# Group-normalized multi-head attention followed by a second gamma-scaled self-attention layer

A Trainium2 kernel in raw Bass, and a series of changes to it. Each change is traced through the code, then its result is given.

For each of eight batches the kernel normalizes the input, projects it to q, k and v, runs eight-head attention, adds the output projection to the input and feeds the result to a second, single-head attention layer. Plans made at build time list what each of 72 slots issues in the steps prologue, first, steady, last and epilogue; the second layer of one batch runs inside the step of the next. The tensor engine fills three rotating banks of `work` plus the score and product banks. The scalar engine does exponentials and copies, the vector engine maxima, hi/lo splits and normalization, gpsimd most of the adds for the denominators, and the sync queue most DMAs. Engines are ordered by counted semaphores, such as `s_w` for filled banks, `s_wa` and `s_wd` for used ones, and `s_stack` for the copies into the q and k stacks.

## The inputs

The reference program's inputs, by name, type and shape:

~~~text
x: float32 [8, 256, 32, 32]
L0_conv_gn_w: float32 [256]
L0_conv_gn_b: float32 [256]
L0_conv_qkv_w: float32 [768, 256]
L0_conv_qkv_b: float32 [768]
L0_conv_proj_w: float32 [256, 256]
L0_conv_proj_b: float32 [256]
L1_conv_Wq: float32 [32, 256]
L1_conv_Wk: float32 [32, 256]
L1_conv_Wv: float32 [256, 256]
L1_conv_gamma: float32 [1]
~~~

## The kernel

This version passes the check below. Parts that the changes do not touch are left out, as marked.

~~~python
from contextlib import ExitStack
import concourse.bass as bass
from concourse import mybir
F32 = mybir.dt.float32
F32R = mybir.dt.float32r
I32 = mybir.dt.int32
ACT = mybir.ActivationFunctionType
ALU = mybir.AluOpType
AX = mybir.AxisListType
P = 128
B, C, T = 8, 256, 1024
KT = C // P
HEADS, CH = 8, 32
GROUPS = 2
GH = HEADS // GROUPS
HALF = T // 2
SB = T // P
QUARTER = T // 4
EPS = 1e-5
NEWTON = 3
SCALE = float(CH) ** -0.25
HI_HI_LO = 3 * CH
ROWS = HI_HI_LO + 2
L0_UNITS, L1_UNITS = 64, 8
SLOTS = L0_UNITS + L1_UNITS
STACK_DMAS = 6 * GH
PRING = 6
L1_AT = 48
PIECES, PIECES1 = 4, 2
PIECE = HALF // PIECES
def spread(plan, start, end, entries):
    for i, e in enumerate(entries):
        plan[start + i * (end - start) // len(entries)].append(e)
def max_entries(g, c):
    return [("M", g, c, j, tb, h) for j in range(GH) for tb in range(4) for h in range(2)] + [("MC", g, c), ("T", g, c)]
def plan_of(kind):
# ... lines 37 to 40 left out
    qk = [[("QK", t, g, n) if n < 2 else ("HL", t, g) for t in range(2) for n in range(3)] for g in range(GROUPS)]
    early = 16
    def sums(g, c, at):
        plan[at].append(("SUM", g, c))
        for p in range(PIECES):
            plan[at + 1 + p].append(("R", g, c, p))
    def sums1():
        for c in range(4):
            at = L1_AT + 4 + 2 * c
            plan[at].append(("SUM1", c))
            for p in range(PIECES1):
                plan[at + 1 + p].append(("R1", c, p))
    if kind == "prologue":
        plan[0] = [("BN", 0), ("BN", 1), ("AGG",), ("G1",), ("G2",), ("NORM",), ("H", 0), ("H", 1)]
        plan[1] = qk[0]
        plan[2] = [("VT", 0, q) for q in range(2)] + [("PB",)]
        plan[3] = chunk[0, 0][:-1]
        plan[4] = chunk[0, 1][:8]
        plan[5] = chunk[0, 0][-1:] + qk[1]
        plan[6] = chunk[0, 1][8:early]
        return plan
    if kind != "first":
        plan[0] += [("A", 3, 0), ("A", 3, 1)]
    if kind == "epilogue":
        sums(1, 1, 2)
        spread(plan, 7, 8, [("P", m, n) for n in range(2) for m in range(KT)])
        spread(plan, 8, 9, [("QK1", n) for n in range(2)] + [("VT1", q) for q in range(4)])
        spread(plan, 9, 10, maxima1)
        sums1()
        return plan
    if before:
        sums(1, 1, 2)
        spread(plan, 7, 13, [("P", m, n) for n in range(2) for m in range(KT)] + [("QK1", n) for n in range(2)])
        spread(plan, 28, 29, [("VT1", 0)])
        spread(plan, 33, 47, [("VT1", q) for q in range(1, 4)])
    spread(plan, 3, 7, [("VT", 1, q) for q in range(2)])
    if after:
        for at, e in ((10, ("BN", 0)), (12, ("BN", 1)), (14, ("AGG",)), (15, ("G1",)), (16, ("G2",)), (17, ("NORM",)),
                      (19, ("H", 0)), (20, ("H", 1))):
            plan[at].append(e)
        spread(plan, 24, 36, [e for e in qk[0] if e[0] == "QK"])
        spread(plan, 34, 38, [("HL", t, 0) for t in range(2)])
        spread(plan, 58, 64, qk[1][:3])
        spread(plan, 64, 70, qk[1][3:])
# ... lines 85 to 103 left out
NO_BANK = ("MC", "MC1", "BN", "AGG", "NORM", "H", "HL", "A", "R", "R1")
SCALAR_USES = ("QK", "VT", "VT1", "SUM", "SUM1")
def attention(nc, x, qkv_wT, qkv_b, gn_w, gn_b, proj_wT, proj_b, wqT, wkT, wvT, gamma, ident_in, gavg_in, out):
# ... lines 107 to 116 left out
    def w_base(kind, b, user="w"):
        n = size[user]
        if kind == "prologue":
            return 0
        if kind == "first":
            return n["prologue"]
        steady = n["prologue"] + n["first"] - n["steady"]
        if kind == "epilogue":
            return steady + n["steady"] * (B - 1) + n["last"]
        return n["steady"] * b + steady
    with ExitStack() as ctx:
        def sb(name, shape, dt=F32):
            return ctx.enter_context(nc.sbuf_tensor(name, shape, dt))
        def sem(name):
            return ctx.enter_context(nc.semaphore(name))
# ... lines 132 to 182 left out
        st = ctx.enter_context(nc.psum_tensor("st", [P, 2, T], F32))
        work = ctx.enter_context(nc.psum_tensor("work", [P, 3, HALF], F32))
        pv = ctx.enter_context(nc.psum_tensor("pv", [P, HALF], F32))
        s_norm_const = sem("s_norm_const")
        s_const = sem("s_const")
        s_ones = sem("s_ones")
        s_x = sem("s_x")
        s_y = sem("s_y")
        s_stats = sem("s_stats")
        s_rsqrt = sem("s_rsqrt")
        s_h = sem("s_h")
        s_w = sem("s_w")
        s_wd = sem("s_wd")
        s_wa = sem("s_wa")
        s_part = sem("s_part")
        s_scaled = sem("s_scaled")
        s_hi = sem("s_hi")
        s_hi1 = sem("s_hi1")
        s_stack = [sem(f"s_stack{g}") for g in range(GROUPS)]
        s_stack1 = sem("s_l1_stack")
        s_mc = [[sem(f"s_mc{g}{c}") for c in range(2)] for g in range(GROUPS)]
        s_mhi = [[sem(f"s_mhi{g}{c}") for c in range(2)] for g in range(GROUPS)]
        s_mrow = [[sem(f"s_mrow{g}{c}") for c in range(2)] for g in range(GROUPS)]
        s_mc1 = sem("s_mc1")
        s_mhi1 = sem("s_mhi1")
        s_mrow1 = sem("s_mrow1")
        s_st0 = sem("s_st0")
        s_st1 = sem("s_st1")
        s_exp0 = sem("s_exp0")
        s_exp1 = sem("s_exp1")
        s_pv0 = sem("s_pv0")
        s_pv1 = sem("s_pv1")
# ... lines 215 to 227 left out
        L1_CHUNK = L1_AT // 16
        def wait_used(eng, e, kind, b):
            if e[0] in SCALAR_USES:
                eng.wait_ge(s_wa, w_base(kind, b, "a") + turn[kind][e])
            else:
                eng.wait_ge(s_wd, w_base(kind, b, "d") + turn[kind][e])
        def unit_use(n):
            if L1_AT <= n < L1_AT + L1_UNITS:
                return 1, n - L1_AT
            return 0, (n if n < L1_AT else n - L1_UNITS)
        def wait_unit_done(eng, sem0, sem1, n, b):
            layer, i = unit_use(n)
            if layer:
                eng.wait_ge(sem1, L1_UNITS * (b - 1) + i + 1)
            else:
                eng.wait_ge(sem0, L0_UNITS * b + i + 1)
        def wait_added(eng, i, b):
            ci, blk, pair = i // 16, i % 16 // 2, i % 2
            if blk == SB - 1:
                eng.wait_ge(s_addv, 8 * b + 2 * ci + pair + 1)
            else:
                eng.wait_ge(s_add0, ADDS0 * b + 12 * ci + 2 * (max(blk, 1) - 1) + pair + 1)
        def last_slot(ci):
            return 16 * ci + 15 + (L1_UNITS if ci >= L1_CHUNK else 0)
        def slots_of(kind):
            if kind == "prologue":
                return []
            if kind == "epilogue":
                return list(range(L1_AT, L1_AT + L1_UNITS))
            return [n for n in range(SLOTS) if kind != "first" or not L1_AT <= n < L1_AT + L1_UNITS]
        def stack_rows(eng, g, t):
            stack = (qs, ks)[t][g]
            hi, lo = part_hi[:, t, :].bitcast(F32), part_lo[:, t, :]
            for r, src in enumerate((hi, hi, lo) if t == 0 else (hi, lo, hi)):
                for j in range(GH):
                    eng.dma_start(stack[CH * r:CH * (r + 1), j, :].bitcast(F32),
                                  src[CH * j:CH * (j + 1), :]).then_inc(s_stack[g], 16)
        def run_steps(eng, step):
            step("prologue", -1)
            step("first", 0)
            with eng.Fori(1, B - 1) as b:
                step("steady", b)
            step("last", B - 1)
            step("epilogue", B)
        block = ctx.enter_context(nc.Block())
        @block.sync
        def _(sp):
            for k in range(KT):
                sp.dma_start(xa[:, k, :], x_v[0, :, k, :]).then_inc(s_x, 16)
            for dst, src in ((gavg[:, :], gavg_in), (gnw[:, :], gn_w), (gnb[:, :], gn_b), (qkvb[:, :], qkv_b)):
                sp.dma_start(dst, src).then_inc(s_norm_const, 16)
            for dst, src in ((wqkv[:, :, :], qkv_wT.rearrange("(k p) o -> p k o", p=P)),
                             (ident[:, :], ident_in),
# ... lines 281 to 284 left out
                             (projb[:, :], proj_b), (gam[:, :], gamma)):
                sp.dma_start(dst, src).then_inc(s_const, 16)
            for c in range(4):
                sp.sem_inc(s_out[c], 16)
            def max_rows(g, c, kind, b):
                wait_used(sp, ("T", g, c), kind, b)
                for part in range(2):
                    r = HI_HI_LO + part
                    for j in range(GH):
                        dst = qs[g][r:r + 1, j, c * HALF:(c + 1) * HALF].bitcast(F32).rearrange("o (t x) -> o t x", x=P)
                        sp.dma_start(dst, mrow[g][c][4 * j:4 * j + 4, part, :].bitcast(F32)).then_inc(s_mrow[g][c], 16)
            def step(kind, b):
                if kind == "prologue":
                    sp.wait_ge(s_part, 1)
                    stack_rows(sp, 0, 0)
                    max_rows(0, 0, kind, b)
                    return
                if kind != "epilogue":
                    sp.wait_ge(s_wd, w_base(kind, b, "d"))
                    sp.wait_ge(s_part, 4 * b + 4)
                    for t in range(2):
                        stack_rows(sp, 1, t)
                if kind in ("first", "steady"):
                    sp.wait_ge(s_h, KT * (b + 1))
                    for k in range(KT):
                        sp.dma_start(xa[:, k, :], x_v[b + 1, :, k, :]).then_inc(s_x, 16)
                if kind == "first":
                    sp.dma_start(y[:, :, :], x_v[0]).then_inc(s_y, 16)
                if kind != "epilogue":
                    max_rows(0, 1, kind, b)
                if kind == "epilogue" or kind == "last" or kind == "steady":
                    wait_used(sp, ("QK1", 1), kind, b)
                    hi, lo = h[:, 0, :], h[:, 1, :]
                    for stack, p0, rows in ((qs1, 0, (hi, hi, lo)), (ks1, CH, (hi, lo, hi))):
                        for r, src in enumerate(rows):
                            sp.dma_start(stack[CH * r:CH * (r + 1), :].bitcast(F32), src[p0:p0 + CH, :]).then_inc(s_stack1, 16)
                if kind != "epilogue":
                    max_rows(1, 0, kind, b)
                if kind in ("first", "steady"):
                    sp.wait_ge(s_part, 4 * b + 6)
                    for t in range(2):
                        stack_rows(sp, 0, t)
                if kind != "first":
                    wait_used(sp, ("T1",), kind, b)
                    for part in range(2):
                        r = HI_HI_LO + part
                        dst = qs1[r:r + 1, :].bitcast(F32).rearrange("o (t x) -> o t x", x=P)
                        sp.dma_start(dst, mrow1[:, part, :].bitcast(F32)).then_inc(s_mrow1, 16)
                if kind != "epilogue":
                    max_rows(1, 1, kind, b)
                if kind != "first":
                    for c in range(4):
                        sp.wait_ge(s_done1, 4 * PIECES1 * (b - 1) + PIECES1 * (c + 1))
                        sp.dma_start(out_v[b - 1, :, :, c * QUARTER:(c + 1) * QUARTER],
                                     raw1[:, c, :, :]).then_inc(s_out[c], 16)
                if kind in ("steady", "last"):
                    sp.dma_start(y[:, :, :], x_v[b]).then_inc(s_y, 16)
                if kind in ("first", "steady"):
                    max_rows(0, 0, kind, b)
            run_steps(sp, step)
            for c in range(4):
                sp.wait_ge(s_out[c], 16 * (B + 1))
        @block.tensor
        def _(pe):
# ... lines 349 to 377 left out
            def product_l0(n, b):
                _, i = unit_use(n)
                g, blk = i // 32, i % 16 // 2
                wait_unit_done(pe, s_exp0, s_exp1, n, b)
                for j in range(GH):
                    last = mm(pv[CH * j:CH * (j + 1), :], vt[:, blk, g * P + CH * j:g * P + CH * (j + 1)],
                              probs[:, (n - 1 + j // 2) % PRING, (j % 2) * HALF:(j % 2 + 1) * HALF],
                              start=(blk == 0), stop=(blk == SB - 1), tile_position=(0, CH * j))
                last.then_inc(s_pv0, 1)
            def pv_free(ci, kind, b):
                if ci == L1_CHUNK and kind != "first":
                    pe.wait_ge(s_copy1, 4 * b)
                elif ci > 0 or kind != "first":
                    pe.wait_ge(s_copy0, 4 * b + ci)
            def product_l1(n, kind, b, between):
                _, i = unit_use(n)
                wait_unit_done(pe, s_exp0, s_exp1, n, b)
                if i == 0:
                    pe.wait_ge(s_copy0, 4 * B if kind == "epilogue" else 4 * b + L1_CHUNK)
                elif i % 2 == 0:
                    pe.wait_ge(s_copy1, 4 * (b - 1) + i // 2)
# ... lines 399 to 408 left out
            def fill_bank(e, kind, b):
# ... lines 410 to 417 left out
                if what == "M":
                    _, g, c, j, tb, half = e
                    if (j, tb, half) == (0, 0, 0) and c == 0:
                        pe.wait_ge(s_stack[g], 16 * STACK_DMAS * (b + (2 if g == 0 else 1)))
                    t0 = c * HALF + tb * P
                    last = mm(bank, qs[g][0:HI_HI_LO, j, t0:t0 + P], ks[g][0:HI_HI_LO, j, half * HALF:(half + 1) * HALF],
# ... lines 424 to 430 left out
                elif what == "T":
                    _, g, c = e
                    pe.wait_ge(s_mc[g][c], b + (2 if (g, c) == (0, 0) else 1))
                    last = nc.tensor.transpose(bank[0:16, 0:P], mcol[:, :], ident[:, :])
                elif what == "T1":
                    pe.wait_ge(s_mc1, b)
                    last = nc.tensor.transpose(bank[0:SB, 0:P], mcol1[:, :], ident[:, :])
                elif what == "SUM":
                    _, g, c = e
                    n_acc = (4 * (b - 1) if (g, c) == (1, 1) else 4 * b) + 2 * g + c + 1
                    pe.wait_ge(s_addv, 2 * n_acc)
                    for j in range(GH):
                        last = mm(bank[CH * j:CH * (j + 1), :], ones[:, 0:CH],
                                  acc[:, c, j // 2, (j % 2) * HALF:(j % 2 + 1) * HALF], start=True, stop=True,
                                  tile_position=(0, CH * j))
                elif what == "SUM1":
                    pe.wait_ge(s_add1, ADDS1 * (b - 1) + 3 * (e[1] + 1))
                    last = mm(bank[:, 0:QUARTER], ones[:, :], acc1[:, 0:QUARTER], start=True, stop=True)
                elif what == "P":
                    _, m, n = e
                    if (m, n) == (0, 0):
                        pe.wait_ge(s_norm, 4 * PIECES * b)
                    for k in range(KT):
                        last = mm(bank, wproj[:, k, m * P:(m + 1) * P], attn[:, k, n * HALF:(n + 1) * HALF],
                                  start=(k == 0), stop=(k == KT - 1))
                elif what == "QK1":
                    n = e[1]
                    wait_used(pe, ("P", KT - 1, n), kind, b)
                    for k in range(KT):
                        last = mm(bank[0:2 * CH, :], wqk1[:, k, :], y[:, k, n * HALF:(n + 1) * HALF],
                                  start=(k == 0), stop=(k == KT - 1))
                elif what == "VT1":
                    for s in range(2):
                        blk = 2 * e[1] + s
# ... lines 465 to 480 left out
                elif what == "QK":
                    _, t, g, n = e
                    if (t, g, n) == (0, 0, 0):
                        pe.wait_ge(s_h, KT * (b + 2))
                        if kind == "prologue":
                            pe.wait_ge(s_const, 16 * 8)
                            pe.wait_ge(s_ones, 4)
                    col = t * C + g * P
                    for k in range(KT):
# ... lines 490 to 499 left out
            def step(kind, b):
                units = slots_of(kind)
                for n, entries in enumerate(plans[kind]):
                    entries = [e for e in entries if e[0] not in NO_BANK]
                    if n in units:
                        scores_by_key(n, kind, b)
                    if L1_AT + 2 <= n < L1_AT + 2 + L1_UNITS and n - 2 in units:
                        if n == L1_AT + 2:
                            wait_used(pe, ("VT1", 3), kind, b)
                        product_l1(n - 2, kind, b, entries)
                        continue
                    for e in entries:
                        fill_bank(e, kind, b)
                    if n == 1 and kind not in ("prologue", "first"):
                        product_l0(SLOTS - 1, b - 1)
                    elif n % 2 and n - 3 in units and unit_use(n - 2)[0] == 0:
                        ci = unit_use(n - 2)[1] // 16
                        if unit_use(n - 2)[1] % 16 == 1:
                            pv_free(ci, kind, b)
                            if ci == 2:
                                wait_used(pe, ("VT", 1, 1), kind, b)
                            elif ci == 0 and kind == "first":
                                wait_used(pe, ("VT", 0, 1), "prologue", b - 1)
                        product_l0(n - 2, b)
            run_steps(pe, step)
        @block.scalar
        def _(act):
            def exponentials(n, kind, b):
                layer, i = unit_use(n)
                if layer:
                    act.wait_ge(s_st1, L1_UNITS * (b - 1) + i + 1)
                else:
                    act.wait_ge(s_st0, L0_UNITS * b + i + 1)
                prev = n - PRING
                if kind == "first" and L1_AT <= prev < L1_AT + L1_UNITS:
                    prev -= -(-(prev - L1_AT + 1) // PRING) * PRING
                if kind == "epilogue" and n < L1_AT + PRING:
                    act.wait_ge(s_pv0, 32 * B)
                    act.wait_ge(s_addv, 8 * B)
                elif prev >= 0:
                    pl, pi = unit_use(prev)
                    if pl:
                        act.wait_ge(s_pv1, L1_UNITS * (b - 1) + pi + 1)
                        act.wait_ge(s_add1, ADDS1 * (b - 1) + 3 * (pi // 2) + 1)
                    else:
                        act.wait_ge(s_pv0, 32 * b + pi // 2 + 1)
                        wait_added(act, pi, b)
                elif kind != "first":
                    act.wait_ge(s_pv0, 32 * b + 1 + prev // 2)
                    wait_added(act, L0_UNITS + prev, b - 1)
                nc.scalar.activation(probs[:, n % PRING, :], st[:, n % 2, :], ACT.Exp).then_inc(s_exp1 if layer else s_exp0, 1)
            def use_bank(e, kind, b):
                i = place[kind][e]
                bank = work[:, i % 3, :]
                if e[0] == "QK" and e[3] == 0:
                    if kind == "prologue" and e == ("QK", 0, 0, 0):
                        act.wait_ge(s_scaled, 1)
                    if e[1] == 0 and e[2] == 1:
                        act.wait_ge(s_stack[0], 16 * STACK_DMAS * (b + 2))
                    elif e[1] == 0 and kind != "prologue":
                        act.wait_ge(s_stack[1], 16 * STACK_DMAS * (b + 1))
                elif e == ("VT", 1, 0) and kind != "first":
                    act.wait_ge(s_pv0, 32 * b)
                elif e[0] == "SUM":
                    n = (4 * (b - 1) if e[1:] == (1, 1) else 4 * b) + 2 * e[1] + e[2]
                    if kind != "first" or e[1:] != (0, 0):
                        act.wait_ge(s_norm, PIECES * n)
                elif e[0] == "SUM1":
                    if e[1] >= 2:
                        act.wait_ge(s_done1, PIECES1 * (4 * (b - 1) + e[1] - 1))
                act.wait_ge(s_w, w_base(kind, b) + i + 1)
                if e[0] == "SUM":
                    last = nc.scalar.copy(rec[:, :], bank)
                elif e[0] == "SUM1":
                    last = nc.scalar.copy(rec1[:, e[1] % 2, :], bank[:, 0:QUARTER])
                elif e[0] == "QK":
                    _, t, g, n = e
                    last = nc.scalar.activation(part_lo[:, t, n * HALF:(n + 1) * HALF], bank, ACT.Identity,
                                                bias=qkbs[:, 2 * t + g:2 * t + g + 1], scale=SCALE)
                elif e[0] == "VT":
                    _, g, q = e
                    last = nc.scalar.copy(vt[:, 4 * q:4 * q + 4, g * P:(g + 1) * P], bank.rearrange("p (s c) -> p s c", s=4))
                else:
                    last = nc.scalar.copy(vt1[:, 2 * e[1]:2 * e[1] + 2, :], bank.rearrange("p (s c) -> p s c", s=2))
                last.then_inc(s_wa, 1)
            def step(kind, b):
                units = slots_of(kind)
                for n, entries in enumerate(plans[kind]):
                    if n in units:
                        exponentials(n, kind, b)
                    for e in entries:
                        if e[0] in SCALAR_USES:
                            use_bank(e, kind, b)
                        elif e[0] == "H":
                            act.wait_ge(s_stats, 6 * (b + 2))
                            if e[1] == 0 and kind != "prologue":
                                act.wait_ge(s_w, w_base(kind, b) + place[kind][("VT", 1, 1)] + 1)
                                if kind != "first":
                                    act.wait_ge(s_stack1, 96 * b)
                            nc.scalar.activation(h[:, e[1], :], xa[:, e[1], :], ACT.Identity, bias=aff_b[:, e[1]:e[1] + 1],
                                                 scale=aff_a[:, e[1]:e[1] + 1]).then_inc(s_h, 1)
                    if kind == "prologue":
                        if n == 1:
                            act.wait_ge(s_part, 2)
                            stack_rows(act, 0, 1)
                        continue
                    if L1_AT + 2 <= n < L1_AT + 2 + L1_UNITS and n % 2 and n - 2 in units:
                        c = (n - L1_AT - 3) // 2
                        act.wait_ge(s_pv1, L1_UNITS * (b - 1) + 2 * c + 2)
                        act.wait_ge(s_out[c], 16 * b)
                        nc.scalar.copy(raw1[:, c, :, :], pv[:, :].rearrange("p (m t) -> p m t", m=KT)).then_inc(s_copy1, 1)
                    ci = 3 if n == 1 and kind != "first" else {last_slot(c) + 2: c for c in range(3)}.get(n, -1)
                    if ci >= 0 and (kind != "epilogue" or ci == 3):
                        bb = b - 1 if ci == 3 else b
                        act.wait_ge(s_pv0, 32 * bb + 8 * (ci + 1))
                        if ci == 0 and kind != "first":
                            act.wait_ge(s_w, w_base(kind, b) + place[kind][("P", KT - 1, 1)] + 1)
                        nc.scalar.copy(attn[:, ci // 2, (ci % 2) * HALF:(ci % 2 + 1) * HALF], pv[:, :]).then_inc(s_copy0, 1)
            run_steps(act, step)
        @block.gpsimd
        def _(pool):
            pool.memset(ones[:, :], 1.0).then_inc(s_ones, 1)
            def step(kind, b):
                if kind == "prologue":
                    return
                base = w_base(kind, b)
                for n in slots_of(kind):
                    layer, i = unit_use(n)
                    if layer:
                        c = i // 2
                        if i % 2 == 0:
                            continue
                        pool.wait_ge(s_exp1, L1_UNITS * (b - 1) + i + 1)
                        if c:
                            pool.wait_ge(s_w, base + place[kind][("SUM1", c - 1)] + 1)
                        a0 = ADDS1 * (b - 1) + 3 * c
                        pool.tensor_tensor(acc1, probs[:, (n - 1) % PRING, :], probs[:, n % PRING, :],
                                           ALU.add).then_inc(s_add1, 1)
                        pool.wait_ge(s_add1, a0 + 1)
                        pool.tensor_tensor(acc1[:, 0:HALF], acc1[:, 0:HALF], acc1[:, HALF:T], ALU.add).then_inc(s_add1, 1)
                        pool.wait_ge(s_add1, a0 + 2)
                        pool.tensor_tensor(acc1[:, 0:QUARTER], acc1[:, 0:QUARTER], acc1[:, QUARTER:HALF],
                                           ALU.add).then_inc(s_add1, 1)
                        continue
                    ci, blk, pair = i // 16, i % 16 // 2, i % 2
                    if blk in (0, SB - 1):
                        continue
                    pool.wait_ge(s_exp0, L0_UNITS * b + i + 1)
                    if blk == 1 and pair == 0:
                        if ci == 0 and kind != "first":
                            pool.wait_ge(s_w, base)
                        elif ci == 1 and kind != "first":
                            pool.wait_ge(s_w, base + place[kind][("SUM", 1, 1)] + 1)
                        elif ci == 3 and kind != "first":
                            pool.wait_ge(s_w, base + place[kind][("SUM1", 3)] + 1)
                        elif ci >= 2:
                            pool.wait_ge(s_w, base + place[kind][("SUM", 0, ci - 2)] + 1)
                    a = acc[:, ci % 2, pair, :]
                    if blk > 1:
                        wait_added(pool, i - 2, b)
                    first = probs[:, (n - 2) % PRING, :] if blk == 1 else a
                    pool.tensor_tensor(a, first, probs[:, n % PRING, :], ALU.add).then_inc(s_add0, 1)
            run_steps(pool, step)
        @block.vector
        def _(dve):
            def use_bank(e, kind, b):
                base = w_base(kind, b)
                i = place[kind][e]
                if e[0] == "M" and e[3:] == (0, 0, 0):
                    g, c = e[1:3]
                    if g == c == 0 and kind != "prologue":
                        dve.wait_ge(s_mc[1][1], b + 1)
                    elif (g, c) == (0, 1):
                        dve.wait_ge(s_mc[0][0], b + 2)
                    elif g:
                        dve.wait_ge(s_mc[g - 1 + c][1 - c], b + 1)
                dve.wait_ge(s_w, base + i + 1)
                bank = work[:, i % 3, :]
                what = e[0]
                if what == "M":
                    _, g, c, j, tb, half = e
                    last = dve.reduce_max(mpart[:, 4 * j + tb, half:half + 1], bank, AX.X)
                elif what == "M1":
                    _, tb, half = e
                    last = dve.reduce_max(mpart1[:, tb, half:half + 1], bank, AX.X)
                elif what in ("T", "T1"):
                    if what == "T":
                        _, g, c = e
                        ahead = 1 if (g, c) == (0, 0) else 0
                        rows, src, done, hi_done, n = (mrow[g][c], bank[0:16, 0:P], s_mrow[g][c], s_mhi[g][c], b + ahead)
                        if kind not in ("prologue", "first") or (kind == "first" and ahead):
                            dve.wait_ge(done, 128 * n)
                    else:
                        rows, src, hi_done, n = mrow1, bank[0:SB, 0:P], s_mhi1, b - 1
                    dve.tensor_scalar(rows[:, 0, :], src, -1.0, None, ALU.mult).then_inc(hi_done, 1)
                    dve.wait_ge(hi_done, n + 1)
                    last = dve.scalar_tensor_tensor(rows[:, 1, :], src, -1.0, rows[:, 0, :].bitcast(F32),
                                                    ALU.mult, ALU.subtract)
                elif what == "P":
                    _, m, n = e
                    if (m, n) == (0, 0):
                        dve.wait_ge(s_y, 16 * b)
                    yy = y[:, m, n * HALF:(n + 1) * HALF]
                    last = dve.scalar_tensor_tensor(yy, bank, outb[:, m:m + 1], yy, ALU.add, ALU.add)
                elif what == "QK1":
                    n = e[1]
                    src = bank[0:2 * CH, :]
                    hi = h[0:2 * CH, 0, n * HALF:(n + 1) * HALF]
                    dve.tensor_copy(hi.bitcast(F32R), src).then_inc(s_hi1, 1)
                    dve.wait_ge(s_hi1, 2 * (b - 1) + n + 1)
                    last = dve.tensor_tensor(h[0:2 * CH, 1, n * HALF:(n + 1) * HALF].bitcast(F32R), src, hi, ALU.subtract)
                elif what == "PB":
                    dve.wait_ge(s_const, 16 * 8)
                    last = dve.tensor_tensor(outb[:, :], bank[:, 0:KT], projb[:, :], ALU.add)
                elif what == "G1":
                    n = 6 * (b + 1)
                    dve.tensor_copy(mu[:, :], bank[:, 0:KT])
                    dve.tensor_tensor(dev[:, :], mv[:, :, 0], bank[:, 0:KT], ALU.subtract).then_inc(s_stats, 1)
                    dve.wait_ge(s_stats, n + 2)
                    dve.tensor_tensor(dev2[:, :], dev[:, :], dev[:, :], ALU.mult).then_inc(s_stats, 1)
                    dve.wait_ge(s_stats, n + 3)
                    last = dve.tensor_tensor(vpd[:, :], dev2[:, :], mv[:, :, 1], ALU.add)
                elif what == "G2":
                    last = dve.tensor_scalar(var[:, :], bank[:, 0:KT], EPS, None, ALU.add)
                last.then_inc(s_wd, 1)
            def normalize(kind, b):
# ... lines 726 to 728 left out
                k = (2 + 3 * NEWTON) * (b + 1)
                dve.tensor_scalar(half[:, :], var[:, :].bitcast(I32), 1, None, ALU.logical_shift_right).then_inc(s_rsqrt, 1)
                dve.wait_ge(s_rsqrt, k + 1)
                dve.tensor_scalar(rstd[:, :].bitcast(I32), half[:, :], -1.0, float(0x5F3759DF), ALU.mult,
# ... lines 733 to 742 left out
                dve.wait_ge(s_stats, n + 4)
                dve.tensor_tensor(mua[:, :], mu[:, :], aff_a[:, :], ALU.mult).then_inc(s_stats, 1)
                dve.wait_ge(s_stats, n + 5)
                dve.tensor_tensor(aff_b[:, :], gnb[:, :], mua[:, :], ALU.subtract).then_inc(s_stats, 1)
                dve.wait_ge(s_stats, n + 6)
            def own_step(e, kind, b):
                if e[0] == "HL":
                    _, t, g = e
                    k = 4 * (b + 1) + 2 * g + t
                    wait_used(dve, ("QK", t, g, 1), kind, b)
                    if g == 0 and kind != "prologue":
                        dve.wait_ge(s_st0, L0_UNITS * b + 32)
                    dve.tensor_copy(part_hi[:, t, :], part_lo[:, t, :]).then_inc(s_hi, 1)
                    dve.wait_ge(s_hi, k + 1)
                    dve.tensor_tensor(part_lo[:, t, :].bitcast(F32R), part_lo[:, t, :], part_hi[:, t, :].bitcast(F32),
                                      ALU.subtract).then_inc(s_part, 1)
                elif e[0] == "R":
                    _, g, c, p = e
                    n = (4 * (b - 1) if (g, c) == (1, 1) else 4 * b) + 2 * g + c
                    if p == 0:
                        wait_used(dve, ("SUM", g, c), kind, b)
                        dve.wait_ge(s_copy0, n + 1)
                    r = rec[:, p * PIECE:(p + 1) * PIECE]
                    dve.reciprocal(r, r).then_inc(s_rec, 1)
                    dve.wait_ge(s_rec, PIECES * n + p + 1)
                    a = attn[:, g, c * HALF + p * PIECE:c * HALF + (p + 1) * PIECE]
                    dve.tensor_tensor(a, a, r, ALU.mult).then_inc(s_norm, 1)
                elif e[0] == "R1":
                    _, c, p = e
# ... lines 772 to 807 left out
                elif e[0] == "MC":
                    _, g, c = e
                    wait_used(dve, ("M", g, c, GH - 1, 3, 1), kind, b)
                    dve.tensor_tensor(mcol[:, :], mpart[:, :, 0], mpart[:, :, 1], ALU.max).then_inc(s_mc[g][c], 1)
                else:
                    wait_used(dve, ("M1", SB - 1, 1), kind, b)
                    dve.tensor_tensor(mcol1[:, :], mpart1[:, :, 0], mpart1[:, :, 1], ALU.max).then_inc(s_mc1, 1)
            def step(kind, b):
                for entries in plans[kind]:
                    for e in entries:
                        if e[0] == "H":
                            continue
                        if e[0] in NO_BANK:
                            own_step(e, kind, b)
                        elif e[0] not in SCALAR_USES:
                            use_bank(e, kind, b)
            s_bn = sem("s_bn")
            for rows in (ks[0][HI_HI_LO:ROWS, :, :], ks[1][HI_HI_LO:ROWS, :, :], ks1[HI_HI_LO:ROWS, :]):
                dve.memset(rows.bitcast(F32), 1.0).then_inc(s_ones, 1)
            dve.wait_ge(s_norm_const, 16 * 4)
            dve.tensor_scalar(qkbs[:, :], qkvb[:, 0:4], SCALE, None, ALU.mult).then_inc(s_scaled, 1)
            run_steps(dve, step)
def kernel(x, L0_conv_gn_w, L0_conv_gn_b, L0_conv_qkv_w, L0_conv_qkv_b, L0_conv_proj_w, L0_conv_proj_b,
           L1_conv_Wq, L1_conv_Wk, L1_conv_Wv, L1_conv_gamma):
    import numpy as np
    import concourse.bacc as bacc
    from concourse.bass_utils import run_bass_kernel_spmd
    def columns(v):
        return np.ascontiguousarray(np.asarray(v).reshape(-1, P).T)
    def parts_first(w):
        w = np.asarray(w)
        return np.swapaxes(w.reshape(HEADS, 3, CH, -1), 0, 1).reshape(3 * C, -1)
    x = np.asarray(x)
    group = np.arange(P) // (C // 32)
# ... lines 842 to 857 left out
    args = [nc.dram_tensor(f"in_{k}", a.shape, mybir.dt.from_np(a.dtype), kind="ExternalInput").ap()
            for k, a in arrays.items()]
    out = nc.dram_tensor("out_0", (B, C, T), F32, kind="ExternalOutput").ap()
# ... lines 861 to 864 left out
~~~

## The check

Each version is built for the chip and then run in the instruction-level simulator with its race detector on. The run must end, and the outputs must be finite and agree with the reference within bounds. A version can fail by a data race (a PSUM bank conflict among them), a semaphore race, a deadlock, NaN or inf, wrong values, a read of memory that it has not written, or a refusal by the build. The simulator fills memory that was never written with NaN and refuses most reads of bytes that still belong to an earlier tile.

## Change 1, to the kernel above

~~~diff
--- before.py
+++ after.py
@@ -54,18 +54,16 @@
         plan[0] = [("BN", 0), ("BN", 1), ("AGG",), ("G1",), ("G2",), ("NORM",), ("H", 0), ("H", 1)]
         plan[1] = qk[0]
         plan[2] = [("VT", 0, q) for q in range(2)] + [("PB",)]
-        plan[3] = chunk[0, 0][:-1]
-        plan[4] = chunk[0, 1][:8]
-        plan[5] = chunk[0, 0][-1:] + qk[1]
-        plan[6] = chunk[0, 1][8:early]
+        spread(plan, 3, 13, chunk[0, 0])
+        spread(plan, 4, 12, qk[1])
+        plan[13] += chunk[0, 1][:early]
         return plan
     if kind != "first":
         plan[0] += [("A", 3, 0), ("A", 3, 1)]
     if kind == "epilogue":
-        sums(1, 1, 2)
-        spread(plan, 7, 8, [("P", m, n) for n in range(2) for m in range(KT)])
-        spread(plan, 8, 9, [("QK1", n) for n in range(2)] + [("VT1", q) for q in range(4)])
-        spread(plan, 9, 10, maxima1)
+        plan[2] += [("P", m, 0) for m in range(KT)] + [("QK1", 0), ("VT1", 0), ("VT1", 1)]
+        sums(1, 1, 3)
+        plan[8] += [("P", m, 1) for m in range(KT)] + [("QK1", 1), ("VT1", 2), ("VT1", 3)] + maxima1
         sums1()
         return plan
     if before:
@@ -448,8 +446,8 @@
                     last = mm(bank[:, 0:QUARTER], ones[:, :], acc1[:, 0:QUARTER], start=True, stop=True)
                 elif what == "P":
                     _, m, n = e
-                    if (m, n) == (0, 0):
-                        pe.wait_ge(s_norm, 4 * PIECES * b)
+                    if m == 0:
+                        pe.wait_ge(s_norm, PIECES * (4 * b - 1 + n))
                     for k in range(KT):
                         last = mm(bank, wproj[:, k, m * P:(m + 1) * P], attn[:, k, n * HALF:(n + 1) * HALF],
                                   start=(k == 0), stop=(k == KT - 1))
@@ -619,6 +617,9 @@
         @block.gpsimd
         def _(pool):
             pool.memset(ones[:, :], 1.0).then_inc(s_ones, 1)
+            for i, rows in enumerate((ks[0][HI_HI_LO:ROWS, :, :], ks[1][HI_HI_LO:ROWS, :, :], ks1[HI_HI_LO:ROWS, :])):
+                pool.wait_ge(s_ones, i + 1)
+                pool.memset(rows.bitcast(F32), 1.0).then_inc(s_ones, 1)
             def step(kind, b):
                 if kind == "prologue":
                     return
@@ -822,8 +823,6 @@
                         elif e[0] not in SCALAR_USES:
                             use_bank(e, kind, b)
             s_bn = sem("s_bn")
-            for rows in (ks[0][HI_HI_LO:ROWS, :, :], ks[1][HI_HI_LO:ROWS, :, :], ks1[HI_HI_LO:ROWS, :]):
-                dve.memset(rows.bitcast(F32), 1.0).then_inc(s_ones, 1)
             dve.wait_ge(s_norm_const, 16 * 4)
             dve.tensor_scalar(qkbs[:, :], qkvb[:, 0:4], SCALE, None, ALU.mult).then_inc(s_scaled, 1)
             run_steps(dve, step)
~~~

The change interleaves the prologue's group 1 projections with the first maxima, splits the epilogue's P work by half with a per-half s_norm wait, and moves the ks and ks1 memsets to gpsimd. Two things are to be checked: whether PIECES * (4 * b - 1 + n) covers every attn piece that P reads, and whether part_hi and part_lo are rewritten only after group 0's s_stack[0] copies.

R numbers its chunks `4 * b` plus 2g + c, with `4 * (b - 1)` for group 1, half 1. Of the batch that P projects, half 0 reads chunks 4(b-1) and 4(b-1)+2, and half 1 reads 4(b-1)+1 and 4(b-1)+3. `act.wait_ge(s_norm, PIECES * n)` in SUM keeps chunks in sequence, so 4 * (4b - 1) increments finish chunks up to 4b - 2, and 16b finish 4b - 1. In the epilogue, b = 8, the waits are 124 and 128, and the last chunk's R pieces stand in slots 4 to 7, ahead of half 1's P in slot 8. Both halves are covered.

In the prologue ("QK", 0, 1, 0) falls in slot 4, and `act.wait_ge(s_stack[0], 16 * STACK_DMAS * (b + 2))` asks for 384. Sync's 12 copies and the 12 that the scalar queue issues at slot 1 give exactly 24 * 16. Later group 1 activations follow in that queue, and HL waits for them through `s_wa`, so neither buffer changes early. The gpsimd memsets are chained by `pool.wait_ge(s_ones, i + 1)` and total the four that the tensor engine awaits.

Verdict: it passes the check.

Result: the version passed the check.

## Change 2, on top of change 1

~~~diff
--- before.py
+++ after.py
@@ -823,6 +823,8 @@
                         elif e[0] not in SCALAR_USES:
                             use_bank(e, kind, b)
             s_bn = sem("s_bn")
+            for rows in (ks[0][HI_HI_LO:ROWS, :, :], ks[1][HI_HI_LO:ROWS, :, :], ks1[HI_HI_LO:ROWS, :]):
+                dve.memset(rows.bitcast(F32), 1.0).then_inc(s_ones, 1)
             dve.wait_ge(s_norm_const, 16 * 4)
             dve.tensor_scalar(qkbs[:, :], qkvb[:, 0:4], SCALE, None, ALU.mult).then_inc(s_scaled, 1)
             run_steps(dve, step)
~~~

The change adds vector-engine memsets of the constant rows of ks[0], ks[1] and ks1, and keeps the gpsimd memsets of the same rows. Two things are to be checked: whether the two engines' writes to each of these rows are ordered, and whether s_ones reaching 4 means that every memset the tensor engine depends on has finished.

The vector engine's three memsets stand before its first wait, and each adds 1 to `s_ones`. Gpsimd writes the same rows of `ks[0]`, `ks[1]` and `ks1`, held back only by `pool.wait_ge(s_ones, i + 1)`. At i = 0 that wait is for 1 and is meant to show that the `ones` memset is complete. The vector engine's first memset can also bring the count to 1, and nothing orders it against gpsimd's first memset. The wait can pass on the wrong increment, so `s_ones` is raced at this line. The two engines' writes to each row are unordered as well, but the raced wait stands on the gpsimd queue in front of all three of its row memsets, so it is met first.

For the tensor engine, gpsimd gives four increments and the vector engine three, seven against `pe.wait_ge(s_ones, 4)`. Two from gpsimd (`ones`, `ks[0]`) and two from the vector engine (`ks[0]`, `ks[1]`) satisfy it while `ks1` is unwritten. Four no longer stands for every memset.

Verdict: it fails with a semaphore race.

Result: the version failed with a semaphore race.

~~~text
SemaphoreRace: Pool (I-5395) waits for semaphore $102 s_ones >= 1, which can be met by Pool (I-5393) (incremented it to 1) and also by DVE (I-6134) (incremented it to 2), DVE (I-6135) (incremented it to 3), DVE (I-6136) (incremented it to 4): on hardware the wait may pass after either.
~~~

## Change 3, to the kernel above

~~~diff
--- before.py
+++ after.py
@@ -53,11 +53,9 @@
     if kind == "prologue":
         plan[0] = [("BN", 0), ("BN", 1), ("AGG",), ("G1",), ("G2",), ("NORM",), ("H", 0), ("H", 1)]
         plan[1] = qk[0]
-        plan[2] = [("VT", 0, q) for q in range(2)] + [("PB",)]
-        plan[3] = chunk[0, 0][:-1]
-        plan[4] = chunk[0, 1][:8]
-        plan[5] = chunk[0, 0][-1:] + qk[1]
-        plan[6] = chunk[0, 1][8:early]
+        plan[2] = [e for e in qk[1] if e[0] == "QK"] + [("VT", 0, q) for q in range(2)] + [("PB",)]
+        plan[3] = chunk[0, 0]
+        plan[4] = [("HL", 0, 1), ("HL", 1, 1)] + chunk[0, 1][:early]
         return plan
     if kind != "first":
         plan[0] += [("A", 3, 0), ("A", 3, 1)]
@@ -448,8 +446,8 @@
                     last = mm(bank[:, 0:QUARTER], ones[:, :], acc1[:, 0:QUARTER], start=True, stop=True)
                 elif what == "P":
                     _, m, n = e
-                    if (m, n) == (0, 0):
-                        pe.wait_ge(s_norm, 4 * PIECES * b)
+                    if m == 0:
+                        pe.wait_ge(s_norm, PIECES * (4 * b - 1 + n))
                     for k in range(KT):
                         last = mm(bank, wproj[:, k, m * P:(m + 1) * P], attn[:, k, n * HALF:(n + 1) * HALF],
                                   start=(k == 0), stop=(k == KT - 1))
~~~

The change moves the prologue's group 1 QK projections ahead of VT, places their HL steps after the first chunk's maxima, and gives P an s_norm wait per half. Two things are to be checked: whether group 1 reaches part_lo and part_hi only after group 0's s_stack[0] copies have read them, and whether PIECES * (4 * b - 1 + n) covers the attn half that P reads.

The group 1 QK entries now stand in slot 2. At the end of slot 1 the scalar engine runs `act.wait_ge(s_part, 2)` and issues its 12 copies of group 0; sync issues the other 12 after `sp.wait_ge(s_part, 1)`. Both counts come from group 0's HL entries in slot 1, which need only group 0's QK, so the wait that follows has no circle. Before ("QK", 0, 1, 0) writes `part_lo`, the scalar engine waits for `16 * STACK_DMAS * (b + 2)` with b = -1, which is 384 = 24 * 16. All 24 copies have landed by then. The HL entries in slot 4 write `part_hi` after `wait_used` on ("QK", t, 1, 1), behind that same wait. The maxima in slot 3 read `qs` and `ks`, so `part_lo` keeps group 1 until HL.

P at half n reads `attn[:, k, n * HALF:(n + 1) * HALF]` for both k. For its batch these are chunks 4(b-1) + n and 4(b-1) + 2 + n, four `s_norm` increments per chunk. SUM's wait on `PIECES * n` keeps chunks in sequence, so 4 * (4b - 1 + n) increments finish chunk 4b - 2 + n and everything before it.

Verdict: it passes the check.

Result: the version passed the check.
